# A change to a kernel

A Trainium2 kernel in Tile for eight cores. Each change is traced through the code before it is run; then its result is given, and at the end why.

## The inputs

From the reference program:

~~~python
kernel_name = 'mk_decoder_preln_d1_seqx_r4_60fcab'
~~~

The reference program's inputs, by name, type and shape, before any split over the cores:

~~~text
x: bfloat16 [2, 1024, 256]
ctx_768: bfloat16 [2, 77, 192]
L0_attn_Wq: bfloat16 [256, 256]
L0_attn_Wk: bfloat16 [256, 256]
L0_attn_Wv: bfloat16 [256, 256]
L0_attn_Wo: bfloat16 [256, 256]
L0_attn_last_k_init: bfloat16 [63, 16, 16]
L0_attn_last_v_init: bfloat16 [63, 16, 16]
L0_xattn_w_q: bfloat16 [256, 1024]
L0_xattn_w_k: bfloat16 [192, 1024]
L0_xattn_w_v: bfloat16 [192, 1024]
L0_xattn_w_out: bfloat16 [1024, 256]
L0_xattn_b_out: bfloat16 [256]
L0_ffn_shared_w1: bfloat16 [256, 1024]
L0_ffn_shared_b1: bfloat16 [1024]
L0_ffn_shared_w2: bfloat16 [1024, 256]
L0_ffn_shared_b2: bfloat16 [256]
L0_ffn_router_w: bfloat16 [256, 8]
L0_ffn_router_b: bfloat16 [8]
L0_ffn_exp_w1: bfloat16 [8, 256, 1024]
L0_ffn_exp_b1: bfloat16 [8, 1024]
L0_ffn_exp_w2: bfloat16 [8, 1024, 256]
L0_ffn_exp_b2: bfloat16 [8, 256]
~~~

## The kernel

This version passes the check below. Lines that stand in the diff are not repeated here, as marked.

~~~python
import concourse.bass as bass
import concourse.tile as tile
# ... lines 3 to 8 stand in the diff
PSUM = bass.MemoryType.PSUM
NEG = -1e30
def input_shard_spec():
    return {}
def kernel(tc, ins, outs):
    nc = tc.nc
    out = outs[0]
# ... lines 16 to 52 stand in the diff
            nc.sync.dma_start(out=t[:], in_=src.partition_broadcast(128))
            return t
        bo_bc = bcast_row("bo_bc", ins["L0_xattn_b_out"][:], 256)
        sb2_bc = bcast_row("sb2_bc", ins["L0_ffn_shared_b2"][:], 256)
# ... lines 57 to 67 stand in the diff
        nc.sync.dma_start(out=sw2[:], in_=ins["L0_ffn_shared_w2"][:, :].rearrange("(k p) f -> p k f", p=128))
        ew1, ew2 = [], []
        for e in range(8):
            a = cst.tile([128, 2, 1024], BF, name=f"ew1_{e}")
            b = cst.tile([128, 8, 256], BF, name=f"ew2_{e}")
            nc.sync.dma_start(out=a[:], in_=ins["L0_ffn_exp_w1"][e, :, :].rearrange("(k p) f -> p k f", p=128))
            nc.sync.dma_start(out=b[:], in_=ins["L0_ffn_exp_w2"][e, :, :].rearrange("(k p) f -> p k f", p=128))
            ew1.append(a)
            ew2.append(b)
        ones = cst.tile([128, 128], BF, name="ones")
        nc.gpsimd.memset(ones[:], 1.0)
# ... lines 79 to 94 stand in the diff
            nc.vector.tensor_copy(maskQ[:, i, :], pt[:, 0:128])
        mhalf = cst.tile([128, 1], F32, name="mhalf")
        nc.gpsimd.memset(mhalf[:], -0.5)
        fsel = cst.tile([128, 8], F32, name="fsel")
        nc.vector.memset(fsel[:], 0.0)
        nc.vector.memset(fsel[:, 0:1], 1.0)
        nc.vector.memset(fsel[:, 4:5], 1.0)
        pid_v = nc.vector.partition_id()
        flag = cst.tile([128, 1], F32, name="flag")
        nc.vector.tensor_copy(flag[:], fsel[:, bass.ds(pid_v, 1)])
        nflag = cst.tile([128, 1], F32, name="nflag")
        nc.vector.tensor_scalar(nflag[:], flag[:], -1.0, 1.0, op0=ALU.mult, op1=ALU.add)
        bsel = cst.tile([128, 8], F32, name="bsel")
        nc.vector.memset(bsel[:, 0:4], 0.0)
# ... lines 109 to 121 stand in the diff
                for o in range(2):
                    nc.tensor.transpose(pt[:, k * 256 + o * 128:k * 256 + o * 128 + 128],
                                        wqkvo[n][:, o, k * 128:(k + 1) * 128], ident[:])
            if n in ("Wq", "Wk"):
                for k in range(2):
                    src = pt[:, k * 256:(k + 1) * 256].rearrange("p (h d) -> p h d", d=16)
                    if n == "Wq":
                        nc.scalar.activation(wT[n][:, k, :, 0:16], src, ACT.Copy, scale=0.25)
                    else:
# ... lines 131 to 140 stand in the diff
            mv = rot.tile([128, 2], F32, tag="mv", name=f"mv_{name}")
            rs = rot.tile([128, 1], F32, tag="rs", name=f"rs_{name}")
            nc.vector.bn_stats(st[0:np_, :], src)
            nc.vector.bn_aggr(mv[0:np_, :], st[0:np_, :])
            nc.vector.tensor_scalar(rs[0:np_, :], mv[0:np_, 1:2], 1e-5, None, op0=ALU.add)
            nc.gpsimd.tensor_tensor(rs[0:np_, :], rs[0:np_, :], mhalf[0:np_, :], ALU.pow)
# ... lines 147 to 158 stand in the diff
            nc.tensor.transpose(ptv[:, k, 0:64], xnh[:, k * 128:(k + 1) * 128], ident[0:64, 0:64])
            for t in range(2):
# ... lines 161 to 178 stand in the diff
                    j = jj * 4 + j4
                    for k in range(2):
# ... lines 181 to 187 stand in the diff
                for k in range(2):
                    nc.tensor.matmul(pv[0:77, :], lhsT=ctxT[:, k, 0:77], rhs=wv2[:, k, jj * 512:(jj + 1) * 512],
                                     start=(k == 0), stop=(k == 1))
# ... lines 191 to 198 stand in the diff
                nc.tensor.matmul(pq[:, 0:256], lhsT=wT["Wq"][:, k, 4 * i:4 * i + 4, :].rearrange("p a b -> p (a b)"),
                                 rhs=xnT[:, k, 64:320], start=(k == 0), stop=(k == 1))
            nc.scalar.copy(QT[:, i, :], pq[:, 0:256])
            pk = bank(f"pk{i}")
            for k in range(2):
                nc.tensor.matmul(pk[:, 0:320], lhsT=wT["Wk"][:, k, 4 * i:4 * i + 4, :].rearrange("p a b -> p (a b)"),
                                 rhs=xnT[:, k, :], start=(k == 0), stop=(k == 1))
            nc.tensor.matmul(pk[:, 0:64], lhsT=kinit_p[0:63, 4 * i:4 * i + 4, :].rearrange("p a b -> p (a b)"),
                             rhs=shf[0:63, 0:64], start=False, stop=True, skip_group_check=True)
# ... lines 208 to 214 stand in the diff
                nc.tensor.matmul(pv[:, 0:256], lhsT=xnT[:, k, 64 * b:64 * b + 128], rhs=wT["Wv"][:, k, :],
                                 start=(k == 0), stop=(k == 1 and b > 0))
            if b == 0:
# ... lines 218 to 226 stand in the diff
            for r in range(4):
                bk = bank(f"s1_{t}{r}")
                nc.tensor.matmul(bk[:], lhsT=ident[:], rhs=maskQ[:].rearrange("p a b -> p (a b)"), start=True, stop=True,
                                 skip_group_check=True)
                s1.append(bk)
            for i in range(4):
                for u in range(2):
                    b = 2 * t + u
                    for r in range(4):
                        nc.tensor.matmul(s1[r][64 * u:64 * u + 64, 128 * i:128 * i + 128],
# ... lines 237 to 250 stand in the diff
                nc.tensor.matmul(bk[:], lhsT=ident[:], rhs=maskT[:].rearrange("p a b -> p (a b)"), start=True, stop=True,
                                 skip_group_check=True)
                for i in range(4):
                    nc.tensor.matmul(bk[:, 128 * i:128 * i + 128], lhsT=negm[:, r, i:i + 1].to_broadcast([128, 128]),
                                     rhs=ident[:], start=False, stop=True, skip_group_check=True)
                s2.append(bk)
            for i in range(4):
                for u in range(2):
                    b = 2 * t + u
                    for r in range(4):
                        nc.tensor.matmul(s2[r][:, 128 * i + 64 * u:128 * i + 64 * u + 64],
                                         lhsT=KT[32 * r:32 * r + 32, i, 64 * b:64 * b + 128],
                                         rhs=QT[32 * r:32 * r + 32, i, 64 * b:64 * b + 64],
                                         start=False, stop=True, skip_group_check=True)
            for r in range(4):
                nc.scalar.activation(PT[:, r].rearrange("p i u q -> p (i u q)"), s2[r][:], ACT.Exp)
            V["PT", t] = PT
        def a_out(t):
            PT = V["PT", t]
            po = bank(f"po{t}")
            pov = po[:, 0:272].rearrange("p (h d) -> p h d", d=17)
            for r in range(4):
                for i in range(4):
                    h = 4 * i + r
                    for u in range(2):
                        nc.tensor.matmul(pov[64 * u:64 * u + 64, h, :], lhsT=PT[:, r, i, u, :], rhs=VA[2 * t + u][:, h, :],
                                         start=True, stop=True, skip_group_check=True)
            V["pov", t] = pov
        def a_norm(t):
# ... lines 280 to 286 stand in the diff
            ao = V["ao", t]
            pt = bankh(f"pt_ao{t}")
# ... lines 289 to 295 stand in the diff
            aoT = V["aoT", t]
            py = bank(f"py{t}")
            nc.tensor.matmul(py[:, 0:256], lhsT=ident[:], rhs=xb[:, t, :], start=True, stop=False)
            for k in range(2):
                nc.tensor.matmul(py[:, 0:256], lhsT=aoT[:, k, :], rhs=wT["Wo"][:, k, :], start=False, stop=(k == 1))
# ... lines 301 to 315 stand in the diff
            xn_ = V["xn" + tag, t]
            pt = bankh(f"pt_xn{tag}{t}")
            for k in range(2):
# ... lines 319 to 325 stand in the diff
                    j = jj * 4 + j4
                    for k in range(2):
                        nc.tensor.matmul(pq[:, j4 * 128:(j4 + 1) * 128], lhsT=wq2[:, k, j * 128:(j + 1) * 128],
                                         rhs=xn2T[:, k, 128 * t:128 * t + 128], start=(k == 0), stop=(k == 1))
                dst = QT2[:, jj * 4:(jj + 1) * 4, :].rearrange("p a b -> p (a b)")
                if jj == 0:
                    nc.scalar.activation(dst, pq[:], ACT.Copy, scale=0.125)
                else:
                    nc.vector.tensor_scalar(dst, pq[:], 0.125, None, op0=ALU.mult)
# ... lines 335 to 341 stand in the diff
                    j = jj * 4 + j4
                    for r in range(2):
                        nc.tensor.matmul(s1[r][:, j4 * 128:j4 * 128 + 77], lhsT=QT2[64 * r:64 * r + 64, j, :],
                                         rhs=KT2[64 * r:64 * r + 64, j, 0:77], start=True, stop=True, skip_group_check=True)
                for r in range(2):
                    nc.vector.tensor_reduce(out=negm[:, r, jj * 4:jj * 4 + 4],
                                            in_=s1[r][:].rearrange("p (j k) -> p j k", j=4)[:, :, 0:77],
                                            axis=AX.X, op=ALU.max, negate=True)
# ... lines 350 to 356 stand in the diff
                    for j4 in range(4):
                        j = jj * 4 + j4
                        nc.tensor.matmul(s2[r][:, j4 * 128:(j4 + 1) * 128], lhsT=negm[:, r, j:j + 1].to_broadcast([128, 128]),
                                         rhs=ident[:], start=(j4 == 0), stop=True, skip_group_check=True)
                for j4 in range(4):
                    j = jj * 4 + j4
                    for r in range(2):
                        nc.tensor.matmul(s2[r][:, j4 * 128:(j4 + 1) * 128], lhsT=KT2[64 * r:64 * r + 64, j, :],
                                         rhs=QT2[64 * r:64 * r + 64, j, :], start=False, stop=True, skip_group_check=True)
                for r in range(2):
                    nc.scalar.activation(P2[:, r, jj * 4:jj * 4 + 4, :].rearrange("p a b -> p (a b)"), s2[r][0:77, :], ACT.Exp)
            V["P2", t] = P2
# ... lines 369 to 376 stand in the diff
            pov = po[:, 0:260].rearrange("p (h d) -> p h d", d=65)
            for hh in range(4):
                h = 4 * g + hh
                nc.tensor.matmul(pov[:, hh, :], lhsT=P2[:, h % 2, h // 2, :], rhs=VA2[:, h, :], start=True, stop=True,
                                 skip_group_check=True)
            nc.vector.reciprocal(rc2[:], pov[:, :, 64])
            nc.vector.tensor_tensor(ao2[:, 4 * g:4 * g + 4, :], pov[:, :, 0:64],
                                    rc2[:].unsqueeze(2).to_broadcast([128, 4, 64]), ALU.mult)
        def b_tr(t, g):
            ao2, ao2T = V["ao2", t], V["ao2T", t]
            ao2f = ao2[:].rearrange("p h d -> p (h d)")
            pt = bankh(f"pt_ao2{t}{g}")
            for j in range(4):
                nc.tensor.transpose(pt[:, j * 128:(j + 1) * 128], ao2f[:, (4 * g + j) * 128:(4 * g + j + 1) * 128], ident[:])
            nc.scalar.copy(ao2T[:, 4 * g:4 * g + 4, :].rearrange("p a b -> p (a b)"), pt[:, 0:512])
        def b_proj(t):
            ao2T = V["ao2T", t]
            hi, lo = V["hl", t]
            py = bank(f"py2_{t}")
            nc.tensor.matmul(py[:, 0:256], lhsT=ident[:], rhs=hi[:], start=True, stop=False)
            nc.tensor.matmul(py[:, 0:256], lhsT=ident[:], rhs=lo[:], start=False, stop=False)
            for j in range(8):
                nc.tensor.matmul(py[:, 0:256], lhsT=ao2T[:, j, :], rhs=wo2[:, j, :], start=False, stop=(j == 7))
            V["x3", t] = py
# ... lines 401 to 406 stand in the diff
                nc.tensor.matmul(pr[:, 0:8], lhsT=xn3T[:, k, 128 * t:128 * t + 128], rhs=rw[:, k, :], start=(k == 0), stop=(k == 1))
            lg = rot.tile([128, 8], F32, tag="lg", name=f"lg{t}")
# ... lines 409 to 427 stand in the diff
        a_probs(1)
        for f in (a_out, a_norm, a_tr, a_proj):
            f(0)
            f(1)
        for t in range(2):
            ln_a(t, V["x2", t][:, 0:256], "b")
        ln_b(0, xn2T, "b")
        b_q(0)
        a_keep(0)
        ln_b(1, xn2T, "b")
        b_scores(0)
        b_q(1)
        a_keep(1)
        b_probs(0)
        b_scores(1)
        b_out(0, 0)
        b_out(0, 1)
        b_tr(0, 0)
        b_probs(1)
        b_out(0, 2)
        b_out(0, 3)
        b_tr(0, 1)
        b_proj(0)
        ln_a(0, V["x3", 0][:, 0:256], "c")
        b_keep(0)
        b_out(1, 0)
        b_out(1, 1)
        b_tr(1, 0)
        ln_b(0, xn3T, "c")
        b_out(1, 2)
        b_out(1, 3)
        b_tr(1, 1)
        b_proj(1)
        router(0)
        ln_a(1, V["x3", 1][:, 0:256], "c")
# ... lines 463 to 509 stand in the diff
            cc.wait_inc(recv, 16, acquire=[every[:]])
# ... lines 511 to 513 stand in the diff
~~~

## The check

Each version is built for the chip and then run in the instruction-level simulator with its race detector on. The run must end, and the outputs must be finite and agree with the reference within bounds. A version can fail by a data race, a semaphore race, a deadlock, NaN or inf, wrong values, a read of memory that it has not written, or a refusal by the build. The simulator fills memory that was never written with NaN and refuses most reads of bytes that still belong to an earlier tile. Tile gives a tile its slot at its first write; tiles of one tag take their slots in the order in which the code first writes them, while other ready work may be reordered; a deadlock over slots is found when the kernel is built.

## Change 1, to the kernel above

~~~diff
--- before.py
+++ after.py
@@ -3,6 +3,10 @@
 from concourse import mybir
 F32 = mybir.dt.float32
 BF = mybir.dt.bfloat16
+FP16 = mybir.dt.float16
+I32 = mybir.dt.int32
+U32 = mybir.dt.uint32
+ET = mybir.EngineType
 ACT = mybir.ActivationFunctionType
 ALU = mybir.AluOpType
 AX = mybir.AxisListType
@@ -16,37 +20,40 @@
     x_d = ins["x"][:, :, :].flatten_outer_dims()
     with tc.tile_pool(name="cst", bufs=1) as cst, \
          tc.tile_pool(name="wk", bufs=1) as wk, \
-         tc.tile_pool(name="rot", bufs=3) as rot, \
-         tc.tile_pool(name="psum", bufs=8, space=PSUM) as psum:
+         tc.tile_pool(name="rot", bufs=3) as rot:
+        ab_cm = tc.tile_pool(name="ab", bufs=1)
+        ab = ab_cm.__enter__()
+        psum_cm = tc.tile_pool(name="psum", bufs=8, space=PSUM)
+        psum = psum_cm.__enter__()
         def bank(name="bk"):
             return psum.tile([128, 512], F32, tag="b", name=name)
         def bankh(name="bh"):
             return psum.tile([128, 1024], BF, tag="b", name=name)
-        wqkvo = {n: cst.tile([128, 2, 256], BF, name=f"ld{n}") for n in ("Wq", "Wk", "Wv", "Wo")}
+        wqkvo = {n: ab.tile([128, 2, 256], BF, name=f"ld{n}") for n in ("Wq", "Wk", "Wv", "Wo")}
         def load_w(eng, n):
             eng.dma_start(out=wqkvo[n][:], in_=ins[f"L0_attn_{n}"][:, :].rearrange("(t p) d -> p t d", p=128))
         load_w(nc.scalar, "Wq")
         load_w(nc.scalar, "Wk")
-        kinit = cst.tile([64, 256], BF, name="kinit")
-        vinit = cst.tile([64, 256], BF, name="vinit")
+        kinit = ab.tile([64, 256], BF, name="kinit")
+        vinit = ab.tile([64, 256], BF, name="vinit")
         pid = nc.sync.partition_id()
-        xb = cst.tile([128, 2, 256], BF, name="xb")
+        xb = ab.tile([128, 2, 256], BF, name="xb")
         nc.sync.dma_start(out=xb[:], in_=x_d[bass.ds(pid * 256, 256), :].rearrange("(t p) d -> p t d", p=128))
-        xh = cst.tile([64, 256], BF, name="xh")
+        xh = ab.tile([64, 256], BF, name="xh")
         nc.sync.dma_start(out=xh[:], in_=x_d[bass.ds(((pid + 7) % 8) * 256 + 192, 64), :])
         nc.sync.dma_start(out=kinit[0:63, :], in_=ins["L0_attn_last_k_init"][:, :, :].rearrange("w h d -> w (h d)"))
         load_w(nc.sync, "Wv")
         nc.sync.dma_start(out=vinit[0:63, :], in_=ins["L0_attn_last_v_init"][:, :, :].rearrange("w h d -> w (h d)"))
         load_w(nc.sync, "Wo")
-        ctx2 = cst.tile([77, 2, 192], BF, name="ctx2")
+        ctx2 = ab.tile([77, 2, 192], BF, name="ctx2")
         nc.sync.dma_start(out=ctx2[:], in_=ins["ctx_768"][:, :, :].rearrange("b s c -> s b c"))
-        wk2 = cst.tile([96, 2, 1024], BF, name="wk2")
-        wv2 = cst.tile([96, 2, 1024], BF, name="wv2")
+        wk2 = ab.tile([96, 2, 1024], BF, name="wk2")
+        wv2 = ab.tile([96, 2, 1024], BF, name="wv2")
         nc.sync.dma_start(out=wk2[:], in_=ins["L0_xattn_w_k"][:, :].rearrange("(k p) o -> p k o", p=96))
         nc.sync.dma_start(out=wv2[:], in_=ins["L0_xattn_w_v"][:, :].rearrange("(k p) o -> p k o", p=96))
-        wq2 = cst.tile([128, 2, 1024], BF, name="wq2")
+        wq2 = ab.tile([128, 2, 1024], BF, name="wq2")
         nc.sync.dma_start(out=wq2[:], in_=ins["L0_xattn_w_q"][:, :].rearrange("(k p) o -> p k o", p=128))
-        wo2 = cst.tile([128, 8, 256], BF, name="wo2")
+        wo2 = ab.tile([128, 8, 256], BF, name="wo2")
         nc.sync.dma_start(out=wo2[:], in_=ins["L0_xattn_w_out"][:, :].rearrange("(k p) o -> p k o", p=128))
         def bcast_row(name, src, n):
             t = cst.tile([128, n], BF, name=name)
@@ -57,11 +64,13 @@
         rb_bc = bcast_row("rb_bc", ins["L0_ffn_router_b"][:], 8)
         rw = cst.tile([128, 2, 8], BF, name="rw")
         nc.sync.dma_start(out=rw[:], in_=ins["L0_ffn_router_w"][:, :].rearrange("(k p) e -> p k e", p=128))
-        b1row = cst.tile([72, 128], BF, name="b1row")
-        nc.sync.dma_start(out=b1row[0:64, :], in_=ins["L0_ffn_exp_b1"][:, :].rearrange("e (t p) -> (e t) p", p=128))
-        nc.sync.dma_start(out=b1row[64:72, :], in_=ins["L0_ffn_shared_b1"][:].rearrange("(t p) -> t p", p=128))
-        b2e = cst.tile([8, 256], BF, name="b2e")
-        nc.sync.dma_start(out=b2e[:], in_=ins["L0_ffn_exp_b2"][:, :])
+        b1blk = cst.tile([128, 9, 128], BF, name="b1blk")
+        nc.gpsimd.memset(b1blk[:], 0.0)
+        b2e = cst.tile([128, 256], BF, name="b2e")
+        nc.gpsimd.memset(b2e[:], 0.0)
+        nc.sync.dma_start(out=b1blk[0:8, 0:8, :], in_=ins["L0_ffn_exp_b1"][:, :].rearrange("e (t p) -> t e p", p=128))
+        nc.sync.dma_start(out=b1blk[0:8, 8, :], in_=ins["L0_ffn_shared_b1"][:].rearrange("(t p) -> t p", p=128))
+        nc.sync.dma_start(out=b2e[0:8, :], in_=ins["L0_ffn_exp_b2"][:, :])
         sw1 = cst.tile([128, 2, 1024], BF, name="sw1")
         sw2 = cst.tile([128, 8, 256], BF, name="sw2")
         nc.sync.dma_start(out=sw1[:], in_=ins["L0_ffn_shared_w1"][:, :].rearrange("(k p) f -> p k f", p=128))
@@ -79,16 +88,16 @@
         ident = cst.tile([128, 128], BF, name="ident")
         nc.gpsimd.affine_select(out=ident[:], in_=ones[:], pattern=[[-1, 128]], compare_op=ALU.is_equal,
                                 fill=0.0, base=0, channel_multiplier=1)
-        shift = cst.tile([128, 128], BF, name="shift")
+        shift = ab.tile([128, 128], BF, name="shift")
         nc.gpsimd.affine_select(out=shift[:], in_=ones[:], pattern=[[-1, 128]], compare_op=ALU.is_equal,
                                 fill=0.0, base=1, channel_multiplier=1)
-        maskT = cst.tile([128, 8, 64], BF, name="maskT")
+        maskT = ab.tile([128, 8, 64], BF, name="maskT")
         nc.gpsimd.memset(maskT[:], 0.0)
         nc.gpsimd.affine_select(out=maskT[:], in_=maskT[:], pattern=[[0, 8], [-1, 64]], compare_op=ALU.is_ge,
                                 fill=NEG, base=-1, channel_multiplier=1)
         nc.gpsimd.affine_select(out=maskT[:], in_=maskT[:], pattern=[[0, 8], [1, 64]], compare_op=ALU.is_ge,
                                 fill=NEG, base=64, channel_multiplier=-1)
-        maskQ = cst.tile([128, 4, 128], BF, name="maskQ")
+        maskQ = ab.tile([128, 4, 128], BF, name="maskQ")
         pt = bankh("pt_mask")
         nc.tensor.transpose(pt[:, 0:128], maskT[:, 0:2, :].rearrange("p a b -> p (a b)"), ident[:])
         for i in range(4):
@@ -109,13 +118,29 @@
         nc.vector.memset(bsel[:, 4:8], 1.0)
         bfl = cst.tile([128, 1], F32, name="bfl")
         nc.vector.tensor_copy(bfl[:], bsel[:, bass.ds(pid_v, 1)])
+        lstrict = cst.tile([128, 128], BF, name="lstrict")
+        pat = cst.tile([128, 8, 256], BF, name="pat")
+        iota = cst.tile([128, 512], FP16, name="iota")
+        iota1 = cst.tile([128, 256], FP16, name="iota1")
+        iota8 = cst.tile([128, 8], F32, name="iota8")
+        ones8 = cst.tile([128, 8], F32, name="ones8")
+        def route_consts():
+            nc.gpsimd.affine_select(out=lstrict[:], in_=ones[:], pattern=[[1, 128]], compare_op=ALU.is_gt,
+                                    fill=0.0, base=0, channel_multiplier=-1)
+            nc.gpsimd.memset(pat[:], 1.0)
+            nc.gpsimd.affine_select(out=pat[:], in_=pat[:], pattern=[[-1, 8], [0, 256]], compare_op=ALU.is_equal,
+                                    fill=0.0, base=0, channel_multiplier=1)
+            nc.gpsimd.iota(iota1[:], pattern=[[1, 256]], base=1, channel_multiplier=0, allow_small_or_imprecise_dtypes=True)
+            nc.gpsimd.iota(iota[:], pattern=[[1, 512]], base=1, channel_multiplier=0, allow_small_or_imprecise_dtypes=True)
+            nc.gpsimd.iota(iota8[:], pattern=[[1, 8]], base=0, channel_multiplier=0, allow_small_or_imprecise_dtypes=True)
+            nc.gpsimd.memset(ones8[:], 1.0)
         wT = {}
         for n in ("Wq", "Wk"):
-            t = cst.tile([128, 2, 16, 32], BF, name=f"T{n}")
+            t = ab.tile([128, 2, 16, 32], BF, name=f"T{n}")
             nc.vector.memset(t[:], 0.0)
             wT[n] = t
         for n in ("Wv", "Wo"):
-            wT[n] = cst.tile([128, 2, 256], BF, name=f"T{n}")
+            wT[n] = ab.tile([128, 2, 256], BF, name=f"T{n}")
         for n in ("Wq", "Wk", "Wv", "Wo"):
             pt = bankh(f"pt_{n}")
             for k in range(2):
@@ -131,10 +156,10 @@
                         nc.vector.tensor_copy(wT[n][:, k, :, 0:16], src)
             else:
                 nc.scalar.copy(wT[n][:].rearrange("p a b -> p (a b)"), pt[:, 0:512])
-        kinit_p = cst.tile([64, 16, 32], BF, name="kinit_p")
+        kinit_p = ab.tile([64, 16, 32], BF, name="kinit_p")
         nc.gpsimd.memset(kinit_p[:], 0.0)
         nc.gpsimd.tensor_copy(kinit_p[0:63, :, 0:16], kinit[0:63, :].rearrange("p (h d) -> p h d", d=16))
-        shf = cst.tile([64, 128], BF, name="shf")
+        shf = ab.tile([64, 128], BF, name="shf")
         nc.vector.tensor_scalar(shf[:], shift[0:64, :], flag[0:64, :], None, op0=ALU.mult)
         def layernorm(src, dst, np_, name, extra=None):
             st = rot.tile([128, 6], F32, tag="st", name=f"st_{name}")
@@ -147,12 +172,12 @@
             if extra is not None:
                 nc.vector.tensor_mul(rs[0:np_, :], rs[0:np_, :], extra)
             nc.vector.tensor_scalar(dst, src, mv[0:np_, 0:1], rs[0:np_, :], op0=ALU.subtract, op1=ALU.mult)
-        xn = wk.tile([128, 2, 256], BF, name="xn")
-        xnh = wk.tile([64, 256], BF, name="xnh")
+        xn = ab.tile([128, 2, 256], BF, name="xn")
+        xnh = ab.tile([64, 256], BF, name="xnh")
         for t in range(2):
             layernorm(xb[:, t, :], xn[:, t, :], 128, f"a{t}")
         layernorm(xh[:], xnh[:], 64, "ah", extra=nflag[0:64, :])
-        xnT = wk.tile([128, 2, 320], BF, name="xnT")
+        xnT = ab.tile([128, 2, 320], BF, name="xnT")
         pt = bankh("pt_xn")
         ptv = pt[:, 0:640].rearrange("p (k n) -> p k n", k=2)
         for k in range(2):
@@ -161,18 +186,18 @@
                 nc.tensor.transpose(ptv[:, k, 64 + t * 128:192 + t * 128], xn[:, t, k * 128:(k + 1) * 128], ident[:])
         nc.vector.tensor_copy(xnT[:], ptv)
         def ctx_prep():
-            ctxs = wk.tile([77, 192], BF, name="ctxs")
+            ctxs = ab.tile([77, 192], BF, name="ctxs")
             nbfl = cst.tile([128, 1], F32, name="nbfl")
             nc.vector.tensor_scalar(nbfl[:], bfl[:], -1.0, 1.0, op0=ALU.mult, op1=ALU.add)
             nc.gpsimd.tensor_scalar(ctxs[:], ctx2[:, 0, :], nbfl[0:77, :], None, op0=ALU.mult)
             nc.vector.scalar_tensor_tensor(ctxs[:], ctx2[:, 1, :], bfl[0:77, :], ctxs[:], op0=ALU.mult, op1=ALU.add)
-            ctxT = wk.tile([96, 2, 128], BF, name="ctxT")
+            ctxT = ab.tile([96, 2, 128], BF, name="ctxT")
             nc.gpsimd.memset(ctxT[:], 0.0)
             pt = bankh("pt_ctx")
             for k in range(2):
                 nc.tensor.transpose(pt[0:96, k * 128:k * 128 + 77], ctxs[:, k * 96:(k + 1) * 96], ident[0:77, 0:77])
             nc.vector.tensor_copy(ctxT[:, :, 0:77], pt[0:96, 0:256].rearrange("p (k n) -> p k n", k=2)[:, :, 0:77])
-            KT2 = wk.tile([128, 8, 128], BF, name="KT2")
+            KT2 = ab.tile([128, 8, 128], BF, name="KT2")
             for jj in range(2):
                 pk = bank(f"pk2_{jj}")
                 for j4 in range(4):
@@ -181,7 +206,7 @@
                         nc.tensor.matmul(pk[:, j4 * 128:(j4 + 1) * 128], lhsT=wk2[:, k, j * 128:(j + 1) * 128], rhs=ctxT[:, k, :],
                                          start=(k == 0), stop=(k == 1))
                 nc.scalar.copy(KT2[:, jj * 4:(jj + 1) * 4, :].rearrange("p a b -> p (a b)"), pk[:])
-            VA2 = wk.tile([77, 16, 65], BF, name="VA2")
+            VA2 = ab.tile([77, 16, 65], BF, name="VA2")
             nc.gpsimd.memset(VA2[:, :, 64:65], 1.0)
             for jj in range(2):
                 pv = bank(f"pv2_{jj}")
@@ -191,8 +216,8 @@
                 nc.scalar.copy(VA2[:, jj * 8:(jj + 1) * 8, 0:64], pv[0:77, :].rearrange("p (h d) -> p h d", d=64))
             return KT2, VA2
         KT2, VA2 = ctx_prep()
-        QT = wk.tile([128, 4, 256], BF, name="QT")
-        KT = wk.tile([128, 4, 320], BF, name="KT")
+        QT = ab.tile([128, 4, 256], BF, name="QT")
+        KT = ab.tile([128, 4, 320], BF, name="KT")
         for i in range(4):
             pq = bank(f"pq{i}")
             for k in range(2):
@@ -208,7 +233,7 @@
             nc.vector.tensor_copy(KT[:, i, :], pk[:, 0:320])
         VA = []
         for b in range(4):
-            va = wk.tile([128, 16, 17], BF, name=f"va{b}")
+            va = ab.tile([128, 16, 17], BF, name=f"va{b}")
             nc.gpsimd.memset(va[:, :, 16:17], 1.0)
             pv = bank(f"pv{b}")
             for k in range(2):
@@ -218,9 +243,8 @@
                 nc.tensor.matmul(pv[:, 0:256], lhsT=shf[0:63, :], rhs=vinit[0:63, :], start=False, stop=True)
             nc.scalar.copy(va[:, :, 0:16], pv[:, 0:256].rearrange("p (h d) -> p h d", d=16))
             VA.append(va)
-        xn2T = wk.tile([128, 2, 256], BF, name="xn2T")
+        xn2T = ab.tile([128, 2, 256], BF, name="xn2T")
         xn3T = wk.tile([128, 2, 256], BF, name="xn3T")
-        comb = wk.tile([128, 2, 8], F32, name="comb")
         V = {}
         def a_scores(t):
             s1 = []
@@ -237,14 +261,14 @@
                                          lhsT=QT[32 * r:32 * r + 32, i, 64 * b:64 * b + 64],
                                          rhs=KT[32 * r:32 * r + 32, i, 64 * b:64 * b + 128],
                                          start=False, stop=True, skip_group_check=True)
-            negm = wk.tile([128, 4, 4], BF, name=f"negm{t}")
+            negm = ab.tile([128, 4, 4], BF, name=f"negm{t}")
             for r in range(4):
                 nc.vector.tensor_reduce(out=negm[:, r, :], in_=s1[r][:].rearrange("p (i k) -> p i k", i=4), axis=AX.X,
                                         op=ALU.max, negate=True)
             V["negm", t] = negm
         def a_probs(t):
             negm = V["negm", t]
-            PT = wk.tile([128, 4, 4, 2, 64], BF, name=f"PT{t}")
+            PT = ab.tile([128, 4, 4, 2, 64], BF, name=f"PT{t}")
             s2 = []
             for r in range(4):
                 bk = bank(f"s2_{t}{r}")
@@ -280,7 +304,7 @@
             pov = V["pov", t]
             rc = rot.tile([128, 16], F32, tag="rc", name=f"rc{t}")
             nc.vector.reciprocal(rc[:], pov[:, :, 16])
-            ao = wk.tile([128, 16, 16], BF, name=f"ao{t}")
+            ao = ab.tile([128, 16, 16], BF, name=f"ao{t}")
             nc.vector.tensor_tensor(ao[:], pov[:, :, 0:16], rc[:].unsqueeze(2).to_broadcast([128, 16, 16]), ALU.mult)
             V["ao", t] = ao
         def a_tr(t):
@@ -289,7 +313,7 @@
             aof = ao[:].rearrange("p h d -> p (h d)")
             for k in range(2):
                 nc.tensor.transpose(pt[:, k * 128:(k + 1) * 128], aof[:, k * 128:(k + 1) * 128], ident[:])
-            aoT = wk.tile([128, 2, 128], BF, name=f"aoT{t}")
+            aoT = ab.tile([128, 2, 128], BF, name=f"aoT{t}")
             nc.scalar.copy(aoT[:].rearrange("p a b -> p (a b)"), pt[:, 0:256])
             V["aoT", t] = aoT
         def a_proj(t):
@@ -301,15 +325,15 @@
             V["x2", t] = py
         def a_keep(t):
             py = V["x2", t]
-            x2b = wk.tile([128, 256], F32, name=f"x2b_{t}")
+            x2b = ab.tile([128, 256], F32, name=f"x2b_{t}")
             nc.vector.tensor_tensor(x2b[:], py[:, 0:256], bo_bc[:], ALU.add)
-            hi = wk.tile([128, 256], BF, name=f"x2hi_{t}")
+            hi = ab.tile([128, 256], BF, name=f"x2hi_{t}")
             nc.gpsimd.tensor_copy(hi[:], x2b[:])
-            lo = wk.tile([128, 256], BF, name=f"x2lo_{t}")
+            lo = ab.tile([128, 256], BF, name=f"x2lo_{t}")
             nc.gpsimd.tensor_tensor(lo[:], x2b[:], hi[:], ALU.subtract)
             V["hl", t] = (hi, lo)
         def ln_a(t, src, tag):
-            xn_ = wk.tile([128, 256], BF, name=f"xn{tag}_{t}")
+            xn_ = (wk if tag == "c" else ab).tile([128, 256], BF, name=f"xn{tag}_{t}")
             layernorm(src, xn_[:], 128, f"{tag}{t}")
             V["xn" + tag, t] = xn_
         def ln_b(t, dstT, tag):
@@ -319,7 +343,7 @@
                 nc.tensor.transpose(pt[:, k * 128:(k + 1) * 128], xn_[:, k * 128:(k + 1) * 128], ident[:])
             nc.scalar.copy(dstT[:, :, 128 * t:128 * t + 128], pt[:, 0:256].rearrange("p (k n) -> p k n", k=2))
         def b_q(t):
-            QT2 = wk.tile([128, 8, 128], BF, name=f"QT2_{t}")
+            QT2 = ab.tile([128, 8, 128], BF, name=f"QT2_{t}")
             for jj in range(2):
                 pq = bank(f"pq2_{t}{jj}")
                 for j4 in range(4):
@@ -335,7 +359,7 @@
             V["QT2", t] = QT2
         def b_scores(t):
             QT2 = V["QT2", t]
-            negm = wk.tile([128, 2, 8], BF, name=f"negmx{t}")
+            negm = ab.tile([128, 2, 8], BF, name=f"negmx{t}")
             for jj in range(2):
                 s1 = [bank(f"x1_{t}{jj}{r}") for r in range(2)]
                 for j4 in range(4):
@@ -350,7 +374,7 @@
             V["negmx", t] = negm
         def b_probs(t):
             QT2, negm = V["QT2", t], V["negmx", t]
-            P2 = wk.tile([77, 2, 8, 128], BF, name=f"P2_{t}")
+            P2 = ab.tile([77, 2, 8, 128], BF, name=f"P2_{t}")
             for jj in range(2):
                 s2 = [bank(f"x2_{t}{jj}{r}") for r in range(2)]
                 for r in range(2):
@@ -369,8 +393,8 @@
         def b_out(t, g):
             P2 = V["P2", t]
             if g == 0:
-                V["ao2", t] = wk.tile([128, 16, 64], BF, name=f"ao2_{t}")
-                V["ao2T", t] = wk.tile([128, 8, 128], BF, name=f"ao2T_{t}")
+                V["ao2", t] = ab.tile([128, 16, 64], BF, name=f"ao2_{t}")
+                V["ao2T", t] = ab.tile([128, 8, 128], BF, name=f"ao2T_{t}")
             ao2 = V["ao2", t]
             rc2 = rot.tile([128, 4], F32, tag="rc2", name=f"rc2_{t}{g}")
             po = bank(f"po2_{t}{g}")
@@ -401,6 +425,12 @@
         def b_keep(t):
             acc[t] = wk.tile([128, 256], F32, name=f"acc{t}")
             nc.vector.tensor_tensor(acc[t][:], V["x3", t][:, 0:256], sb2_bc[:], ALU.add)
+        M = wk.tile([128, 2, 8], BF, name="M")
+        O = wk.tile([128, 2, 2, 8], F32, name="O")
+        comb = wk.tile([128, 2, 128], BF, name="comb")
+        nc.gpsimd.memset(comb[:], 0.0)
+        wsel = wk.tile([128, 2, 2], F32, name="wsel")
+        diag = wk.tile([128, 2, 2, 128], BF, name="diag")
         def router(t):
             pr = bank(f"pr{t}")
             for k in range(2):
@@ -409,19 +439,35 @@
             nc.vector.tensor_tensor(lg[:], pr[:, 0:8], rb_bc[:], ALU.add)
             m8 = rot.tile([128, 8], F32, tag="m8", name=f"m8{t}")
             nc.vector.max(m8[:], lg[:])
+            ix = rot.tile([128, 8], U32, tag="ix", name=f"ix{t}")
+            nc.vector.max_index(ix[:], m8[:], lg[:])
+            ixf = rot.tile([128, 2], F32, tag="ixf", name=f"ixf{t}")
+            nc.vector.tensor_copy(ixf[:], ix[:, 0:2])
+            for a in range(2):
+                nc.vector.tensor_scalar(O[:, t, a, :], iota8[:], ixf[:, a:a + 1], None, op0=ALU.is_equal)
+            nc.vector.tensor_tensor(M[:, t, :], O[:, t, 0, :], O[:, t, 1, :], ALU.add)
             nm = rot.tile([128, 1], F32, tag="nm", name=f"nm{t}")
-            nc.vector.tensor_scalar(nm[:], m8[:, 0:1], -1.0, None, op0=ALU.mult)
+            nc.gpsimd.tensor_scalar(nm[:], m8[:, 0:1], -1.0, None, op0=ALU.mult)
             ex = rot.tile([128, 8], F32, tag="ex", name=f"ex{t}")
             zz = rot.tile([128, 1], F32, tag="zz", name=f"zz{t}")
+            e2 = rot.tile([128, 1], F32, tag="e2", name=f"e2{t}")
             nc.scalar.activation(ex[:], lg[:], ACT.Exp, bias=nm[:], accum_out=zz[:])
-            em = rot.tile([128, 8], F32, tag="em", name=f"em{t}")
-            ss = rot.tile([128, 1], F32, tag="ss", name=f"ss{t}")
-            nc.vector.scalar_tensor_tensor(em[:], lg[:], m8[:, 1:2], ex[:], op0=ALU.is_ge, op1=ALU.mult, accum_out=ss[:])
+            nc.scalar.activation(e2[:], m8[:, 1:2], ACT.Exp, bias=nm[:])
+            V["rt", t] = (zz, e2)
+        def router_w(t):
+            zz, e2 = V["rt", t]
             dn = rot.tile([128, 1], F32, tag="dn", name=f"dn{t}")
-            nc.vector.scalar_tensor_tensor(dn[:], zz[:], 1e-9, ss[:], op0=ALU.mult, op1=ALU.add)
-            nc.vector.reciprocal(dn[:], dn[:])
-            nc.vector.tensor_scalar(comb[:, t, :], em[:], dn[:], None, op0=ALU.mult)
+            nc.vector.tensor_scalar(dn[:], zz[:], 1e-9, e2[:], op0=ALU.mult, op1=ALU.add)
+            nc.vector.tensor_scalar(dn[:], dn[:], 1.0, None, op0=ALU.add)
+            nc.vector.reciprocal(wsel[:, t, 0:1], dn[:])
+            nc.vector.tensor_tensor(wsel[:, t, 1:2], wsel[:, t, 0:1], e2[:], ALU.mult)
+            ctmp = rot.tile([128, 8], F32, tag="ctmp", name=f"ctmp{t}")
+            nc.vector.tensor_scalar(ctmp[:], O[:, t, 0, :], wsel[:, t, 0:1], None, op0=ALU.mult)
+            nc.vector.scalar_tensor_tensor(comb[:, t, 0:8], O[:, t, 1, :], wsel[:, t, 1:2], ctmp[:], op0=ALU.mult, op1=ALU.add)
+            for a in range(2):
+                nc.vector.tensor_scalar(diag[:, t, a, :], ident[:], wsel[:, t, a:a + 1], None, op0=ALU.mult)
         acc = [None, None]
+        route_consts()
         a_scores(0)
         a_scores(1)
         a_probs(0)
@@ -463,47 +509,181 @@
         b_keep(1)
         ln_b(1, xn3T, "c")
         router(1)
-        pt = bankh("pt_b1")
-        nc.tensor.transpose(pt[:, 0:72], b1row[:], ident[0:72, 0:72])
-        b1T = cst.tile([128, 72], F32, name="b1T")
-        nc.vector.tensor_copy(b1T[:], pt[:, 0:72])
-        combb = wk.tile([128, 2, 8], BF, name="combb")
-        nc.vector.tensor_copy(combb[:], comb[:])
-        pt = bankh("pt_cb")
-        for t in range(2):
-            nc.tensor.transpose(pt[0:8, 128 * t:128 * t + 128], combb[:, t, :], ident[:])
-        cT = wk.tile([8, 256], BF, name="cT")
-        nc.vector.tensor_copy(cT[:], pt[0:8, 0:256])
-        mine = wk.tile([128, 512], BF, name="mine")
-        for e in range(9):
-            w1, w2 = (sw1, sw2) if e == 0 else (ew1[e - 1], ew2[e - 1])
-            bo = 64 if e == 0 else 8 * (e - 1)
-            hT = rot.tile([128, 8, 256], BF, tag="hT", name=f"hT{e}")
-            for f2 in range(4):
-                ph = bank(f"ph{e}_{f2}")
-                for ff in range(2):
-                    f = f2 * 2 + ff
-                    for k in range(2):
-                        nc.tensor.matmul(ph[:, ff * 256:(ff + 1) * 256], lhsT=w1[:, k, f * 128:(f + 1) * 128], rhs=xn3T[:, k, :],
-                                         start=(k == 0), stop=(k == 1))
-                    nc.scalar.activation(hT[:, f, :], ph[:, ff * 256:(ff + 1) * 256], ACT.Gelu, bias=b1T[:, bo + f:bo + f + 1])
-            py = bank(f"pe{e}")
+        psum_cm.__exit__(None, None, None)
+        ab_cm.__exit__(None, None, None)
+        fw_cm = tc.tile_pool(name="fw", bufs=1, reuse_waits="tile")
+        fw = fw_cm.__enter__()
+        ps_h_cm = tc.tile_pool(name="ps_h", bufs=2, space=PSUM, reuse_waits="tile")
+        ps_h = ps_h_cm.__enter__()
+        ps_y_cm = tc.tile_pool(name="ps_y", bufs=2, space=PSUM, reuse_waits="tile")
+        ps_y = ps_y_cm.__enter__()
+        ps_a_cm = tc.tile_pool(name="ps_a", bufs=1, space=PSUM, reuse_waits="tile")
+        ps_a = ps_a_cm.__enter__()
+        def h2(name):
+            return ps_h.tile([128, 4, 256], F32, tag="h", name=name)
+        pacc = ps_a.tile([128, 2, 256], F32, name="pacc")
+        misc = ps_a.tile([128, 512], F32, tag="misc", name="misc")
+        mine = fw.tile([128, 512], BF, name="mine")
+        yT = fw.tile([128, 2, 768], BF, name="yT")
+        PS = fw.tile([128, 2, 2, 512], BF, name="PS")
+        cntf = fw.tile([128, 8], F32, name="cntf")
+        basef = fw.tile([128, 16], F32, name="basef")
+        nc.gpsimd.memset(basef[:], 0.0)
+        regs = fw.tile([1, 16], I32, name="regs")
+        G = fw.tile([128, 4, 256], BF, name="G")
+        cT = fw.tile([128, 256], BF, name="cT")
+        with tc.manual_schedule(engines={ET.PE, ET.Activation}):
+            hS = fw.tile([128, 8, 256], BF, name="hS")
+            for hf in range(2):
+                ph = h2(f"phS{hf}")
+                for b in range(2):
+                    nc.tensor.matmul(ph[:, 2 * b:2 * b + 2, :], lhsT=b1blk[:, 8, :], rhs=pat[:, 4 * hf + 2 * b:4 * hf + 2 * b + 2, :],
+                                     start=True, stop=True, skip_group_check=True)
+                    for f in (2 * b, 2 * b + 1):
+                        for k in range(2):
+                            nc.tensor.matmul(ph[:, f, :], lhsT=sw1[:, k, (4 * hf + f) * 128:(4 * hf + f + 1) * 128],
+                                             rhs=xn3T[:, k, :], start=False, stop=True, skip_group_check=True)
+                nc.scalar.activation(hS[:, 4 * hf:4 * hf + 4, :].rearrange("p a b -> p (a b)"),
+                                     ph[:].rearrange("p a b -> p (a b)"), ACT.Gelu)
+            nc.tensor.matmul(misc[:, 0:8], lhsT=lstrict[:], rhs=M[:, 0, :], start=True, stop=True, skip_group_check=True)
+            nc.tensor.matmul(misc[:, 8:16], lhsT=ones[:], rhs=M[:, 0, :], start=False, stop=True, skip_group_check=True)
+            nc.tensor.matmul(misc[:, 8:16], lhsT=lstrict[:], rhs=M[:, 1, :], start=False, stop=True, skip_group_check=True)
+            for t in range(2):
+                nc.tensor.matmul(misc[:, 16:24], lhsT=ones[:], rhs=M[:, t, :], start=False, stop=True, skip_group_check=True)
+            nc.vector.tensor_scalar(regs[:, 0:8], misc[0:1, 16:24], 1.0, None, op0=ALU.max)
+            q = fw.tile([128, 2, 8], F32, name="q")
+            PE_ = [fw.tile([128, 2, 256], BF, name=f"PE{e}") for e in range(8)]
+            for t in range(2):
+                nc.vector.scalar_tensor_tensor(q[:, t, :], misc[:, 8 * t:8 * t + 8], 1.0, M[:, t, :], op0=ALU.add, op1=ALU.mult)
+            for e in range(8):
+                for t in range(2):
+                    nc.vector.tensor_scalar(PE_[e][:, t, :], iota1[:], q[:, t, e:e + 1], None, op0=ALU.is_equal)
+            nc.vector.tensor_copy(cntf[:], misc[:, 16:24])
+            nc.vector.tensor_tensor_scan(basef[:, 1:9], ones8[:], cntf[:], 0.0, op0=ALU.mult, op1=ALU.add)
+            nc.vector.tensor_copy(regs[:, 8:16], basef[0:1, 0:8])
+            for t in range(2):
+                router_w(t)
+            ss = fw.tile([128, 2, 2], F32, name="ss")
+            sp = fw.tile([128, 2, 8], F32, name="sp")
+            for t in range(2):
+                nc.vector.tensor_tensor(sp[:, t, :], q[:, t, :], basef[:, 0:8], ALU.add)
+            for t in range(2):
+                for a in range(2):
+                    junk = rot.tile([128, 8], F32, tag="junk", name=f"junk{t}{a}")
+                    nc.vector.scalar_tensor_tensor(junk[:], O[:, t, a, :], 1.0, sp[:, t, :], op0=ALU.mult, op1=ALU.mult,
+                                                   accum_out=ss[:, t, a:a + 1])
+            for t in range(2):
+                for a in range(2):
+                    nc.vector.tensor_scalar(PS[:, t, a, :], iota[:], ss[:, t, a:a + 1], None, op0=ALU.is_equal)
             for t in range(2):
                 for f in range(8):
-                    last = f == 7 and e > 0
-                    nc.tensor.matmul(py[:, t * 256:(t + 1) * 256], lhsT=hT[:, f, 128 * t:128 * t + 128], rhs=w2[:, f, :],
-                                     start=(f == 0), stop=last)
-                if e == 0:
-                    nc.tensor.matmul(py[:, t * 256:(t + 1) * 256], lhsT=cT[:, 128 * t:128 * t + 128], rhs=b2e[:],
-                                     start=False, stop=True)
-            for t in range(2):
-                src = py[:, t * 256:(t + 1) * 256]
-                if e == 0:
-                    nc.vector.tensor_tensor(acc[t][:], src, acc[t][:], ALU.add)
+                    nc.tensor.matmul(pacc[:, t, :], lhsT=hS[:, f, 128 * t:128 * t + 128], rhs=sw2[:, f, :],
+                                     start=(t == 0 and f == 0), stop=True, skip_group_check=True)
+            kw = dict(skip_runtime_bounds_check_because="counts of 256 tokens that each pick two experts")
+            pe, ac, dv = nc.tensor, nc.scalar, nc.vector
+            val = {}
+            for eng, et in ((pe, ET.PE), (ac, ET.Activation)):
+                for h in range(2):
+                    _, vs = nc.values_load_multi_w_load_instructions(regs[0:1, 4 * h:4 * h + 4], engines=[et], min_val=1, max_val=256, **kw)
+                    for j in range(4):
+                        val[et, "n", 4 * h + j] = vs[j]
+            for h in range(2):
+                _, vs = nc.values_load_multi_w_load_instructions(regs[0:1, 8 + 4 * h:12 + 4 * h], engines=[ET.DVE], min_val=0, max_val=512, **kw)
+                for j in range(4):
+                    val[ET.DVE, "b", 4 * h + j] = vs[j]
+            for e in range(0, 8, 2):
+                n0, n1 = val[ET.PE, "n", e], val[ET.PE, "n", e + 1]
+                pe.move_shape([pe.shape_register(2 * e + j) for j in range(4)],
+                              [[(1, n0)], [(1, n0), (256, 2)], [(1, n1)], [(1, n1), (256, 2)]])
+                n0, n1 = val[ET.Activation, "n", e], val[ET.Activation, "n", e + 1]
+                ac.move_shape([ac.shape_register(2 * e + j) for j in range(4)],
+                              [[(1, n0), (256, 4)], [(1, n0), (256, 2)], [(1, n1), (256, 4)], [(1, n1), (256, 2)]])
+            hTs = {}
+            xg = {}
+            def gather(e):
+                r1 = pe.shape_register(2 * e)
+                pg = ps_a.tile([128, 2, 256], F32, tag="misc", name=f"pg{e}")
+                for d in range(2):
+                    for t in range(2):
+                        pe.matmul(pg[:, d, :].shape_from_register(r1), lhsT=V["xnc", t][:, d * 128:(d + 1) * 128],
+                                  rhs=PE_[e][:, t, :].shape_from_register(r1), start=(d == 0 and t == 0), stop=True,
+                                  skip_group_check=True)
+                xg[e] = rot.tile([128, 2, 256], BF, tag="xg", name=f"xg{e}")
+                rb = ac.shape_register(2 * e + 1)
+                ac.activation(xg[e][:].shape_from_register(rb), pg[:].shape_from_register(rb), ACT.Copy)
+            def mm1(e):
+                r1, r2 = pe.shape_register(2 * e), pe.shape_register(2 * e + 1)
+                ra = ac.shape_register(2 * e)
+                hT = rot.tile([128, 8, 256], BF, tag="hT", name=f"hT{e}")
+                hTs[e] = hT
+                for hf in range(2):
+                    ph = h2(f"ph{e}_{hf}")
+                    for b in range(2):
+                        f0 = 4 * hf + 2 * b
+                        pe.matmul(ph[:, 2 * b:2 * b + 2, :].shape_from_register(r2), lhsT=b1blk[:, e, :],
+                                  rhs=pat[:, f0:f0 + 2, :].shape_from_register(r2), start=True, stop=True, skip_group_check=True)
+                        for f in (2 * b, 2 * b + 1):
+                            for k in range(2):
+                                pe.matmul(ph[:, f, :].shape_from_register(r1),
+                                          lhsT=ew1[e][:, k, (4 * hf + f) * 128:(4 * hf + f + 1) * 128],
+                                          rhs=xg[e][:, k, :].shape_from_register(r1),
+                                          start=False, stop=True, skip_group_check=True)
+                    ac.activation(hT[:, 4 * hf:4 * hf + 4, :].shape_from_register(ra), ph[:].shape_from_register(ra), ACT.Gelu)
+            def mm2(e):
+                r1 = pe.shape_register(2 * e)
+                py = ps_y.tile([128, 2, 256], F32, tag="y", name=f"py{e}e")
+                for d in range(2):
+                    for f in range(8):
+                        pe.matmul(py[:, d, :].shape_from_register(r1), lhsT=ew2[e][:, f, d * 128:(d + 1) * 128],
+                                  rhs=hTs[e][:, f, :].shape_from_register(r1), start=(f == 0 and d == 0), stop=True,
+                                  skip_group_check=True)
+                dv.tensor_copy(yT[:, :, bass.ds(val[ET.DVE, "b", e], 256)], py[:])
+            gather(0)
+            gather(1)
+            mm1(0)
+            pG = h2("pG")
+            for st in range(4):
+                for t in range(2):
+                    for a in range(2):
+                        nc.tensor.matmul(pG[:, st, 128 * t:128 * t + 128], lhsT=PS[:, t, a, st * 128:(st + 1) * 128],
+                                         rhs=diag[:, t, a, :], start=(st % 2 == 0 and t == 0 and a == 0), stop=True,
+                                         skip_group_check=True)
+            nc.vector.tensor_copy(G[:].rearrange("p a b -> p (a b)"), pG[:].rearrange("p a b -> p (a b)"))
+            miscT = ps_y.tile([128, 2, 256], BF, tag="y", name="miscT")
+            for t in range(2):
+                nc.tensor.transpose(miscT[:, 0, 128 * t:128 * t + 128], comb[:, t, :], ident[:])
+            nc.vector.tensor_copy(cT[:], miscT[:, 0, :])
+            for e in range(1, 8):
+                if e < 7:
+                    gather(e + 1)
+                mm1(e)
+                mm2(e - 1)
+                if e == 1:
+                    for t in range(2):
+                        nc.tensor.matmul(pacc[:, t, :], lhsT=cT[:, 128 * t:128 * t + 128], rhs=b2e[:], start=False, stop=True,
+                                         skip_group_check=True)
+            mm2(7)
+            ysl = fw.tile([128, 4, 256], BF, name="ysl")
+            for g in range(2):
+                pt = ps_y.tile([128, 2, 256], BF, tag="y", name=f"ptr{g}")
+                for s_ in range(2):
+                    st = 2 * g + s_
+                    for d in range(2):
+                        nc.tensor.transpose(pt[:, s_, d * 128:(d + 1) * 128], yT[:, d, st * 128:(st + 1) * 128], ident[:])
+                if g == 0:
+                    nc.vector.tensor_copy(ysl[:, 0:2, :], pt[:])
                 else:
-                    dst = mine[:, t * 256:(t + 1) * 256] if e == 8 else acc[t][:]
-                    nc.vector.scalar_tensor_tensor(dst, src, comb[:, t, e - 1:e], acc[t][:], op0=ALU.mult, op1=ALU.add)
-        every = wk.tile([128, 8, 512], BF, name="every")
+                    nc.scalar.copy(ysl[:, 2:4, :], pt[:])
+            for st in range(4):
+                for t in range(2):
+                    nc.tensor.matmul(pacc[:, t, :], lhsT=G[:, st, 128 * t:128 * t + 128], rhs=ysl[:, st, :],
+                                     start=False, stop=True, skip_group_check=True)
+            for t in range(2):
+                nc.vector.tensor_tensor(mine[:, t * 256:(t + 1) * 256], pacc[:, t, :], acc[t][:], ALU.add)
+        ps_a_cm.__exit__(None, None, None)
+        ps_y_cm.__exit__(None, None, None)
+        ps_h_cm.__exit__(None, None, None)
+        every = fw.tile([128, 8, 512], BF, name="every")
         with tc.collective(replica_groups=[list(range(8))], shared_outs=[every[:]], sems=1) as cc:
             (recv,) = cc.sems
             cc.remote_dma_broadcast_einops(every[:], mine[:], remote_sem=recv, repeat="R p f -> S p R f")
@@ -511,3 +691,4 @@
         o = out[:, :, :].flatten_outer_dims()
         nc.sync.dma_start(out=o.rearrange("(r t p) d -> p (r t) d", r=8, p=128),
                           in_=every[:].rearrange("p r (t d) -> p (r t) d", d=256))
+        fw_cm.__exit__(None, None, None)
~~~

### Trace

1. Hunks in order.
- New dtype names and `ET`.
- Pools `ab` and `psum` are entered by hand. Attention tiles move from `cst`/`wk` to `ab`.
- `b1row` becomes `b1blk [128,9,128]`, and `b2e` becomes `[128,256]`. Both are zeroed, then loaded.
- `route_consts` writes `lstrict`, `pat`, `iota`, `iota1`, `iota8` and `ones8`.
- `router` gains indices `ix`, one-hots `O` and mask `M`. `router_w` makes `wsel`, `comb` and `diag`.
- The dense loop over nine FFNs goes. `psum` and `ab` close; `fw`, `ps_h`, `ps_y` and `ps_a` open.
- The new body covers the shared FFN, ranks, shape registers, gather, `mm1`, `mm2`, scatter by `G`, and `every` in `fw`.

2. Do the pools nest and fit? The exit order is `psum`, `ab`, then later `ps_a`, `ps_y`, `ps_h`, `fw`: last in, first out. PSUM: `ps_h` has 2 tiles of 4×256×4 = 4 KiB, which is 4 banks. `ps_y` takes 2 banks; `pacc` and `misc` take 2. The total is 8. In SBUF the expert and shared weights take 72 KiB, `hT` 12 KiB and `fw` about 33 KiB, and `ab` is gone before `fw`. With `ab` gone, that is far from the limit.

3. Bias by matmul: does it reach the right rows? `b1blk[0:8, e, :]` holds row t as bias chunk t, and `pat[p, j, :]` is 1 where p equals j. So `lhsT=b1blk[:, e, :]` with `rhs=pat[:, f0:f0+2, :]` gives chunk f0+j in column group j. Rows 8 to 127 are zero from the memset, which Tile orders before the DMAs. Each bias matmul has `start=True` and covers one bank, `ph[:, 2b:2b+2, :]`. The later matmuls accumulate in that bank only.

4. Ranks. `lstrict[p,i]` is 1 for i−p > 0. `misc[:, 0:8]` starts the bank. Columns 8:16 follow with `start=False`: the bits there are clear, so `ones`·M0 overwrites and `lstrict`·M1 adds. Columns 16:24 overwrite at t=0 and add at t=1. This matches the Trainium skill's PSUM page, where `first_mm` clears bits over the whole 2 KiB bank. `q` is (rank+1)·M, so an unchosen token has 0, which `iota1` (1 to 256) never equals. Values up to 512 are exact in FP16.

5. Bases. `basef` is zeroed, and the scan writes columns 1:9, so `basef[:, 0:8]` is the exclusive sum. `ss` selects q+base. Every slot 1 to 512 is used exactly once, as 256 tokens each pick two. `regs` holds max(count,1) and the bases. A zero count runs one zero column, and the base does not advance.

6. Weights. The old form divided exp by 1e-9·zz plus the sum of the two kept terms. The new one has `dn` = 1e-9·zz + e2 + 1, with the top term exp(0)=1. The values are equal. `comb` columns 8 to 127 stay zero, so `cT` times `b2e` sees eight experts only. `nm` on GpSimd reads SBUF `m8`, which is legal.

7. Register-shaped operands. For n=60: `gather` writes `pg[:, d, 0:60]`, and ACT copies with counts 60 and 2, step 256. `mm1` reads `xg` and `PE_` over 60 columns, and the Gelu moves 60×4. `pg` and `py` are one bank with one `start=True` at the first matmul. Group d=1 finds cleared bits and overwrites, then accumulates.

8. Now `dv.tensor_copy(yT[:, :, bass.ds(val[ET.DVE, "b", e], 256)], py[:])`. It reads 256 columns while the matmuls wrote n. Is this a read of foreign bytes? `py` takes its slot at its first write, so the tile owns the whole slot when the copy runs, but columns 60 to 255 carry no value of it. Under them lies data from `psum`, whose eight banks were filled full width by `s1` and `s2` (`ident` times `maskQ`/`maskT`, 512 columns). The bytes are therefore written and finite. If ownership is kept per byte, the simulator would refuse the read; if per tile, it passes. The printed lines do not settle this, so it stays the main risk.

9. Does the junk reach an output? The copy for e=0 fills columns 0 to 255, and e=1 rewrites from base 60 on. All eight run on DVE in code order over a dynamically placed range. The last copy ends at most at 512+256 = 768, the width of `yT`. The transposes read columns 0 to 511, each last written by its owning expert. Junk remains only past 511, unread. So no value fault arises.

10. Slots and deadlock. PE order: shared FFN, ranks, `pacc`, `gather(0)`, `gather(1)`, `mm1(0)`, `pG`, transposes, loop. `pg0` waits for DVE's reads of `misc`, which need only earlier PE work. `pg1` waits for ACT's copy of `pg0`, behind the loads and `move_shape`. Tag "h" runs phS0, phS1, ph0_0, ph0_1, pG, ph1_0, ph1_1: `ph1_1` waits for the DVE copy of `pG`, which needs PE work before it. Tag "y" runs miscT, py0, py1 and so on; `py1` waits for the copy of `miscT` to `cT`. `xg` and `hT` have three slots, with at most two or three live. No cycle.

11. `pacc`: one `start` at t=0, f=0. The t=1 columns overwrite, then `b2e` and `G` terms add without a start. DVE reads once at the end. `pG` starts at st 0 and 2, one per bank. `G` is [slot, token] and `ysl` is [slot, d], so the sums are right.

12. `every` now lies where `ab` tiles may have been, and peers write it. `shared_outs=[every[:]]` names it to the collective, whose ready signals peers wait for, and Tile orders those after the former owners. The wait on `recv` for 16 precedes the output DMA.

13. Weighing. Ranks, bases, banks, shapes and orders all close. The riskiest new access is `py[:]` beyond n. The slot's assignment to `py` at its first write, the full-width earlier writes and the overwriting in `yT` close it, unless ownership is followed byte by byte. The forecast is a pass, with a refused stale read as the main alternative.

Verdict before the run: it passes the check (chance of passing: 62 in 100).

### Result

The version read memory that it had not written, or went out of bounds.

~~~text
concourse.bass_interp.WorkerFailure: Worker process crashed during simulation: 1 (exit code 1), 2 (exit code 1), 3 (exit code 1), 4 (exit code 1), 5 (exit code 1), 6 (exit code 1), 7 (exit code 1), 8 (exit code 1)
Worker 1 raised RuntimeError: Attempt to read data for psum tensor py0e_1478 (id: 99) accessed memory that's potentially conflicting with
- x2_111_946 (line 29, id: 70)
- po2_12_1038 (line 29, id: 79)
~~~

## Trying a fix

Step 8 found it: ownership is kept per byte. The copy in `mm2(0)` reads `py0e` at full width, but its matmuls wrote only n columns per half; the rest belongs to `po2_12` (columns 0 to 259) and `x2_111` (beneath, to 511). Every `py` needs a full-width write.

~~~diff
--- before.py
+++ after.py
@@ -530,4 +530,6 @@
         basef = fw.tile([128, 16], F32, name="basef")
         nc.gpsimd.memset(basef[:], 0.0)
+        zlhs = fw.tile([128, 128], BF, name="zlhs")
+        nc.gpsimd.memset(zlhs[:], 0.0)
         regs = fw.tile([1, 16], I32, name="regs")
         G = fw.tile([128, 4, 256], BF, name="G")
@@ -633,8 +635,9 @@
                 r1 = pe.shape_register(2 * e)
                 py = ps_y.tile([128, 2, 256], F32, tag="y", name=f"py{e}e")
+                pe.matmul(py[:], lhsT=zlhs[:], rhs=pat[:, 0:2, :], start=True, stop=True, skip_group_check=True)
                 for d in range(2):
                     for f in range(8):
                         pe.matmul(py[:, d, :].shape_from_register(r1), lhsT=ew2[e][:, f, d * 128:(d + 1) * 128],
-                                  rhs=hTs[e][:, f, :].shape_from_register(r1), start=(f == 0 and d == 0), stop=True,
+                                  rhs=hTs[e][:, f, :].shape_from_register(r1), start=False, stop=True,
                                   skip_group_check=True)
                 dv.tensor_copy(yT[:, :, bass.ds(val[ET.DVE, "b", e], 256)], py[:])
~~~

Zeros times the finite `pat` write all 512 columns of each `py` with `start=True`; the sixteen shaped matmuls then add to zero. The copy reads only bytes of its own tile. `zlhs` costs 256 bytes per partition, and no bank is added. Slot order is unchanged. The remaining risk is a later fault that the early stop hid, such as in the dynamic `yT` copies or the exchange through `every`. Chance of passing: 73 in 100.

The patched version passed the check.

The run confirms that with a full-width write to each `py`, the check passes; the patched version was not run on a chip. The patch removes the refused read for all eight experts, at the price of one added matmul per expert, and keeps the change whole. By the code it mends no wrong output value: the columns that it zeroes are overwritten in `yT` or never read, so what it satisfies is the check's rule. The three edits were only run together. "Every `py` needs a full-width write" is too strict: a copy limited to the n written columns would also leave no foreign byte in the read.

## Why change 1 failed

The check states the rule: the simulator refuses most reads of bytes that still belong to an earlier tile. Before the change the dense loop's matmuls wrote both 256-column halves of its `py` in full, the same halves that its DVE instructions read. On a chip the excess would be stale numbers, overwritten in `yT` by the next copy or left past column 511, unread. By the code only the checker objects.

The trace in hindsight. Step 8 went wrong in its weighing. It found the exact line and the exact bytes, then said "The printed lines do not settle this", and step 13 let "The slot's assignment to `py` at its first write" close it. The check's own text settles it, since it speaks of bytes and not of slots. Taking the slot does not make columns n to 255 of a half belong to `py`. That the old bytes are finite answers a NaN question, not this one. With 512 picks over eight experts, n cannot be 256 for all, so an unwritten tail is certain for some expert.

Step 7 is sound for `pg` and `ph`, because their readers use a register shape with the same n; `py[:]` is the unshaped reader of a tile written by count, a contrast that was on the page. One phrase of step 7 is false: `PE_` is read by `gather`, not by `mm1`, which takes `xg`, `pat`, `b1blk` and `ew1`; the fault does not turn on it. Step 10's tag "y" order, `miscT` before `py0`, agrees with the code, but step 8 did not use it to ask who owned the bank. Step 9's reasoning about values stands.

To carry over. Where a matmul writes a tile through a register shape and the reader takes the full tile, compare the two widths at the smallest count: the simulator refuses the unwritten tail if its bytes still belong to an earlier tile, however harmless their values are.
